# A change to a kernel

A Trainium2 kernel in raw Bass. Each change is traced through the code before it is run; then its result is given, and at the end why.

## The inputs

From the reference program:

~~~python
kernel_name = 'mk_gnn_ffn_d2_gnn_r8_1fa3ff'
~~~

The reference program's inputs, by name, type and shape:

~~~text
x: float32 [3750, 512]
src: int32 [60000]
dst: int32 [60000]
edge_type_8: int32 [60000]
edge_weight: float32 [60000]
L0_gnn_Wfc: float32 [8, 64, 512]
L0_gnn_Wa: float32 [8, 128]
L0_gnn_w1: float32 [256, 512]
L0_gnn_b1: float32 [256]
L0_gnn_w2: float32 [512, 256]
L0_gnn_b2: float32 [512]
L0_gnn_ln_g: float32 [512]
L0_gnn_ln_b: float32 [512]
L0_ffn_gate_weight: float32 [512, 16]
L0_ffn_w1: float32 [16, 512, 512]
L0_ffn_b1: float32 [16, 512]
L0_ffn_w2: float32 [16, 512, 512]
L0_ffn_b2: float32 [16, 512]
L1_gnn_W: float32 [512, 512]
L1_gnn_a_src: float32 [8, 64]
L1_gnn_a_dst: float32 [8, 64]
L1_gnn_et_emb: float32 [8, 8]
L1_gnn_ln_gamma: float32 [512]
L1_gnn_ln_beta: float32 [512]
L1_ffn_Wr: float32 [8, 512]
L1_ffn_br: float32 [8]
L1_ffn_W1: float32 [8, 512, 256]
L1_ffn_b1: float32 [8, 256]
L1_ffn_W2: float32 [8, 256, 512]
L1_ffn_b2: float32 [8, 512]
~~~

## The kernel

This version passes the check below. Parts that the changes do not touch are left out, as marked.

~~~python
from contextlib import ExitStack
import concourse.bass as bass
from concourse import mybir
F32 = mybir.dt.float32
BF16 = mybir.dt.bfloat16
I32 = mybir.dt.int32
ALU = mybir.AluOpType
ACT = mybir.ActivationFunctionType
AX = mybir.AxisListType.X
P = 128
N = 3750
D = 512
KC = D // P
NT = -(-N // P)
NPAD = NT * P
H, DH = 8, 64
E = 60000
CH = 16
GE = 256
J = GE // P
GC = 15
CL = GC * GE
EPAD = CH * CL
NG = EPAD // GE
NGR = -(-E // GE)
SB = 2 * GE
TBLK = 5
HD = D // 2
GS = GC - 2 * TBLK + 1
PB = GC - GS
HELD = GS - 1
SBT = 6
LEAD = 4
DR = 5
PICKS = CH * TBLK
PICKS_BEFORE = (3, 0)
TURNS_AT = ({**{28 + 3 * n: ("d", n) for n in range(10)}, **{58 + 3 * n: ("d", 11 + n) for n in range(4)}, 76: ("d", 10), **{m: ("g", i) for i, m in enumerate((4, 9, 14, 45, 60, 70))}},
            {**{4 + 4 * n: ("d", n) for n in range(10)}, **{44 + 4 * n: ("d", 11 + n) for n in range(4)}, 78: ("d", 10), **{m: ("g", i) for i, m in enumerate((2, 7, 21, 37, 53, 74))}})
OH = 4
HT = NT // 2
STEPS = NGR + NT - 1
OPEN = 4
# ... lines 43 to 48 stand in the diff
WIDE_FROM = 128
WIDE_GROUP = 104
HD = D // 2
GP = NG // 2
WORD = 256
PAD_DST = NPAD - 1
EPS = 1e-5
BIG = 1.0e30
TB = 3
NB = NT // TB
BT = TB * P
DFF0 = 256
E0 = 16
CAP = N // E0 * 2
Q0 = 4
PQ = CAP // Q0
E1, DFF1 = 8, 256
F1 = DFF1 // P
MT = (2 * N + E1 * (P - 1)) // P
NEVER = 9999.0
assert PB == 2 * TBLK - 1 and all(len(a) == GC + GS for a in TURNS_AT) and HT * H <= P and HT * 2 == NT
assert NT % TB == 0 and MT % TB == 0 and NGR < WORD and GP <= P and J == 2 and PQ * Q0 == CAP and NG >= NGR and P * CH * GC * J == EPAD
class Chain:
    def __init__(self, eng, sem):
        self.eng, self.sem, self.base, self.k, self.i, self.per = eng, sem, 0, 0, None, 0
    def enter(self, i, per):
        self.base, self.k, self.i, self.per = self.base + self.k, 0, i, per
    def leave(self, rounds):
        assert self.k == self.per, (self.k, self.per)
        self.base, self.k, self.i = self.base + rounds * self.per, 0, None
    def __call__(self, ins):
        self.k += 1
        ins.then_inc(self.sem, 1)
        if self.i is None:
            self.eng.wait_ge(self.sem, self.base + self.k)
        else:
            self.eng.wait_ge(self.sem, self.i * self.per + (self.base + self.k))
def wait_here(eng, sem, value, passed):
    eng.wait_ge(sem, value)
# ... lines 88 to 92 left out
def setup(k):
    nc = k.nc
    with ExitStack() as ctx:
        sem = lambda n: nc.alloc_semaphore(name="setup_" + n)
# ... lines 97 to 149 left out
def normalise(k, out, t):
    return k.nc.vector.tensor_scalar(out, k.x[:, t, :], k.mv[:, t, 0:1], k.rstd[:, bass.ds(t, 1)], ALU.subtract, ALU.mult)
def front(k, name, layer, I, w_dram, a_src_dram, a_dst_dram):
    nc = k.nc
    slope = 0.01 if layer == 0 else 0.2
    with ExitStack() as ctx:
        sem = lambda n: nc.alloc_semaphore(name=name + n)
# ... lines 157 to 178 left out
        pick_width = lambda b: pick_cols(b).stop - b * SB
        early = sb("early", [P, 2 * S], BF16)
        w = sb("w", [P, KC, D], F32)
        z = sb("z", [P, 2, D], F32)
        hn, a_b = (early[:, n * 2 * 2 * D:(n + 1) * 2 * 2 * D].bitcast(F32).rearrange("p (a d) -> p a d", a=2) for n in range(2))
        late_rows = edge[:, 2, 0:S].bitcast(BF16)
        row_slots = [a.rearrange("p (r n) -> p r n", r=2) for a in (early[:, :], late_rows)]
        onehot = w[:, :, :].rearrange("p c n -> p (c n)").bitcast(BF16).rearrange("p (u a n) -> p u a n", u=OH, a=2)
        masked = z
        hn_t = lambda c, at: (k.alpha[:, at] if c == KC - 1 else edge[:, c, at])
        bounds = edge[:, 0:2, :].rearrange("p a n -> p (a n)").bitcast(BF16).rearrange("p (a n) -> p a n", a=4)
        PREV, NEXT, TO_FIRST, TO_LAST = range(4)
        bn = sb("bn", [P, 2, SBT, 6], F32)
        table = sb("table", [P, 3, NT, H], BF16)
        s_src, s_dst_nodes = sb("s_src", [P, NT, H], F32), sb("s_dst", [P, NT, H], F32)
        room = d[:, KC * D:]
        rest = room[:, 0:NT * H].rearrange("p (t h) -> p t h", h=H)
        by_kind = room[:, NT * H:NT * H + P].rearrange("p (c h) -> p c h", h=H)
        et = room[:, NT * H + P:NT * H + P + H]
        spare = room[:, NT * H + P + H:]
        wa = spare[:, 0:KC * 2 * H].rearrange("p (c n) -> p c n", c=KC)
        incl, std = (spare[:, KC * 2 * H + n * NT:KC * 2 * H + (n + 1) * NT] for n in range(2))
        picked = d[:, (GC - HELD) * GE:]
        g_d = edge[:, 2, S:S + DR * GE].rearrange("p (r j n) -> p r j n", r=DR, j=J)
        cc = sb("cc", [P, 3, 2, CH], F32)
        pen = sb("pen", [P, 3], F32)
        carry = sb("carry", [H, CH + 2], F32)
        carry_sum = sb("carry_sum", [H, CH + 2], F32)
        flags = wide[:, 0:CL].bitcast(BF16).rearrange("p (a n) -> p a n", a=2)
        group_of = w[:, 0:2, 0:STEPS]
        if layer == 0:
            dst_rows = k.columns[0:GP, :, :].rearrange("p n j -> p (n j)")[:, 0:2 * GE].rearrange("p (a n) -> p a n", a=2)
        rows = sb("rows", [H, CH], F32)
        back = sb("back", [P, CH], F32)
        init = sb("init", [P, 1], F32)
        loaded, chain_sem, scan_chain = sem("loaded"), sem("chain"), sem("scan_chain")
        x_padded, x_loaded = sem("x_padded"), [sem(f"x_loaded{b}") for b in range(NT // SBT)]
        lists_loaded, dst_loaded, parts_ready, parts_stored = sem("lists_loaded"), sem("dst_loaded"), sem("parts_ready"), sem("parts_stored")
        filled, table_filled, onehots_made, onehots_used, hist_ready, ranks_ready, first_ready = (
# ... lines 218 to 227 stand in the diff
        onehot_ready, selected, mask_done, block_done = sem("onehot_ready"), sem("selected"), sem("mask_done"), sem("block_done")
        wide_loaded, bounds_ready, bounds_stored, bounds_loaded = (
            sem("wide_loaded"), sem("bounds_ready"), sem("bounds_stored"), sem("bounds_loaded"))
        kinds_loaded, kinds_ready, kinds_spread, mod_read = sem("kinds_loaded"), sem("kinds_ready"), sem("kinds_spread"), sem("mod_read")
        to_pe, from_pe, to_act, from_act = sem("to_pe"), sem("from_pe"), sem("to_act"), sem("from_act")
        back_pe, back_out, back_act = sem("back_pe"), sem("back_out"), sem("back_act")
        rows_loaded, columns_ready, columns_made, wide_read, flags_ready, logs_in, logs_out = (
            sem(n) for n in ("rows_loaded", "columns_ready", "columns_made", "wide_read", "flags_ready", "logs_in", "logs_out"))
        SG = 4
        NSG = -(-NT // SG)
        group_tiles = lambda g: range(g * SG, min(NT, (g + 1) * SG))
        s_t = d[0:2 * H, (GC - HELD) * GE:(GC - HELD) * GE + 2 * SG * P].rearrange("s (u n) -> s u n", u=2)
        s_taken, s_turned = sem("s_taken"), sem("s_turned")
        G0 = PB
        block_cols = lambda g: slice(g * GE, (g + 1) * GE)
        picked_at = lambda i, j: slice((i % HELD * J + j) * P, (i % HELD * J + j + 1) * P)
        sums = [k.ps[n] for n in (7, 2, 3, 4, 1)]
        MP = -(-CL // 512)
        piece = lambda m: slice(m * 512, min(CL, (m + 1) * 512))
        turns_at = TURNS_AT[layer]
        turn_order = [turns_at[m] for m in sorted(turns_at)]
        with nc.Block() as block:
            @block.sync
            def _(sp):
                def load_x(b):
                    rows = I["x"] if layer == 0 else k.x_rows
                    last = NT // SBT - 1
                    full = SBT - 1 if layer == 0 and b == last else SBT
                    sp.dma_start(k.x[:, b * SBT:b * SBT + full, :],
                                 rows[b * SBT * P:(b * SBT + full) * P, :].rearrange("(t p) d -> p t d", p=P)).then_inc(x_loaded[b], 16)
                    if layer == 0 and b == last:
                        sp.wait_ge(x_padded, 1)
                        sp.dma_start(k.x[0:N - (NT - 1) * P, NT - 1, :], rows[(NT - 1) * P:N, :]).then_inc(x_loaded[b], 16)
                load_x(0)
                sp.dma_start(w[:, :, :], w_dram.rearrange("(c p) n -> p c n", p=P)).then_inc(loaded, 16)
                sp.dma_start(a_b[:, 0, :], a_src_dram.partition_broadcast(P)).then_inc(loaded, 16)
                sp.dma_start(a_b[:, 1, :], a_dst_dram.partition_broadcast(P)).then_inc(loaded, 16)
                for b in range(1, NT // SBT):
                    load_x(b)
                if layer == 0:
# ... lines 268 to 270 left out
                    sp.dma_start(k.src_chunks[:, :], I["src_chunks"][:, G0 * J * CH:]).then_inc(lists_loaded, 16)
# ... lines 272 to 284 left out
                    sp.dma_start(et[:, :], I["et_by_kind"]).then_inc(kinds_loaded, 16)
                sp.wait_ge(s_copied, 2)
                sp.dma_start(k.src_scores.rearrange("(t p) h -> p t h", p=P), s_src[:, :, :]).then_inc(s_stored, 16)
                keys, tiles = (a.rearrange("(c f) -> c f", c=CH)[:, 0:S] for a in (k.src_key, k.src_tile))
                def load_rows(c):
                    if c >= 2:
                        sp.wait_ge(onehot_ready, (c - 1) * TBLK)
                    sp.dma_start(row_slots[c % 2][:, 0, :], keys[c].partition_broadcast(P)).then_inc(keys_loaded[c % 2], 16)
                    if c >= 2:
                        sp.wait_ge(mask_done, (c - 1) * TBLK)
                    sp.dma_start(row_slots[c % 2][:, 1, :], tiles[c].partition_broadcast(P)).then_inc(tiles_loaded[c % 2], 16)
                if layer == 1:
                    load_rows(0)
                for n in range(NT):
                    if layer == 0 and n == 4:
                        sp.wait_ge(parts_ready, 1)
                        sp.dma_start(k.src_key.rearrange("(p n) -> p n", p=P), split[:, 0, :]).then_inc(parts_stored, 16)
                        sp.dma_start(k.src_tile.rearrange("(p n) -> p n", p=P), split[:, 1, :]).then_inc(parts_stored, 16)
                    if layer == 0 and n == 10:
                        sp.wait_ge(parts_stored, 32)
                        load_rows(0)
                    sp.wait_ge(z_copied, n + 1)
                    sp.dma_start(k.z_rows.rearrange("(t p) d -> t p d", p=P)[n], z[:, n % 2, :]).then_inc(z_stored[n % 2], 16)
                sp.wait_ge(z_ready, NT)
                load_rows(1)
                load_rows(2)
                load_rows(3)
                if layer == 1:
                    sp.dma_start(bounds, k.run_bounds.rearrange("a p n -> p a n")).then_inc(bounds_loaded, 16)
                for c in range(4, CH):
                    load_rows(c)
                if layer == 0:
                    sp.wait_ge(bounds_ready, 4)
                    sp.dma_start(k.run_bounds.rearrange("a p n -> p a n"), bounds).then_inc(bounds_stored, 16)
            @block.gpsimd
            def _(pool):
                def pick(i):
                    if i >= HELD:
                        pool.wait_ge(turned, turn_order.index(("g", i - HELD)) + 1)
# ... lines 324 to 332 stand in the diff
                    pool.wait_ge(lists_loaded, 32)
                if layer == 0:
                    pool.wait_ge(s_stored, 16)
                else:
                    pool.wait_ge(s_copied, 2)
                for i in range(PICKS_BEFORE[layer]):
                    pick(i)
                if layer == 0:
# ... lines 341 to 348 stand in the diff
                    pick(i)
            @block.vector
            def _(dve):
                v = nc.vector
                chain = Chain(dve, chain_sem)
                def stats(b):
                    dve.wait_ge(x_loaded[b], 32 if layer == 0 and b == NT // SBT - 1 else 16)
                    for j in range(SBT):
                        ins = v.bn_stats(bn[:, b % 2, j, :], k.x[:, b * SBT + j, :])
                    chain(ins)
                    for j in range(SBT):
                        ins = v.bn_aggr(k.mv[:, b * SBT + j, :], bn[:, b % 2, j, :])
                    ins.then_inc(var_ready, 1)
                def norm(b):
                    dve.wait_ge(std_ready, b + 1)
                    chain(v.reciprocal(k.rstd[:, b * SBT:(b + 1) * SBT], std[:, b * SBT:(b + 1) * SBT]))
                    for j in range(SBT):
                        n = b * SBT + j
                        if n >= 2:
                            dve.wait_ge(hn_turned, n - 1)
                        normalise(k, hn[:, n % 2, :], n).then_inc(hn_ready, 1)
                stats(0)
                stats(1)
                norm(0)
                dve.wait_ge(loaded, 48)
                prod = d[:, 0:KC * D].rearrange("p (c n) -> p c n", c=KC)
                for s in range(2):
                    chain(v.tensor_tensor(prod, w[:, :, :], a_b[:, s, :].unsqueeze(1).to_broadcast([P, KC, D]), ALU.mult))
                    ins = v.tensor_reduce(wa[:, :, s * H:(s + 1) * H], prod.rearrange("p c (h d) -> p c h d", h=H), AX, ALU.add)
                    if s == 0:
                        chain(ins)
                ins.then_inc(wa_ready, 1)
                for b in range(1, NT // SBT):
                    if b + 1 < NT // SBT:
                        stats(b + 1)
                    norm(b)
                dve.wait_ge(s_turned, NSG)
                scores = k.ps[5][:, 0:NT * 2 * H].rearrange("p (t s h) -> p t s h", t=NT, s=2)
                v.tensor_copy(s_src[:, :, :], scores[:, :, 0, :]).then_inc(s_copied, 1)
                v.tensor_copy(s_dst_nodes[:, :, :], scores[:, :, 1, :]).then_inc(s_copied, 1)
                dve.wait_ge(s_copied, 2)
# ... lines 390 to 396 left out
                ins.then_inc(table_ready, 1)
# ... lines 398 to 509 left out
            def _(pe):
# ... lines 511 to 517 left out
                def score(g):
# ... lines 519 to 525 left out
                    mm.then_inc(scored, 1)
# ... lines 527 to 539 left out
                def count(b):
                    pe.wait_ge(onehots_made, b + 1)
                    for t in range(TO):
                        mm = nc.tensor.matmul(k.ps[5][:, 0:NT], oh_lo[:, b % 2, t, :], oh_hi[:, b % 2, t, :],
                                              start=(b == 0 and t == 0), stop=(b == NOH - 1 and t == TO - 1))
                    mm.then_inc(onehots_used, 1)
                for n in range(LEAD):
                    turn(n)
                pe.wait_ge(wa_ready, 1)
                for n in range(NT):
                    if n + LEAD < NT:
                        turn(n + LEAD)
                    if n % SG == SG - 1 or n == NT - 1:
                        score(n // SG)
                        if n >= SG:
                            turn_scores(n // SG - 1)
                turn_scores(NSG - 1)
                for n in range(NT):
                    if n >= 2:
                        pe.wait_ge(z_copied, n - 1)
                    for c in range(KC):
                        mm = nc.tensor.matmul(k.ps[3 + n % 2][:, :], hn_t(c, slice(n * P, (n + 1) * P)), w[:, c, :], start=(c == 0), stop=(c == KC - 1))
                    mm.then_inc(z_ready, 1)
                    if layer == 0 and n >= 2:
                        count(n - 2)
                    if layer == 1 and n >= 6 and n % 3 == 0 and n // 3 - 2 < MP:
                        spread_kinds(n // 3 - 2)
                if layer == 0:
                    for b in range(NT - 2, NOH):
                        count(b)
                    pe.wait_ge(hist_ready, 1)
                    nc.tensor.matmul(k.ps[6][:, 0:NT], k.before[:, :], hist, start=True, stop=True)
                    nc.tensor.matmul(k.ps[6][:, P:P + NT], k.ones[:, :], hist, start=True, stop=True).then_inc(ranks_ready, 1)
                    pe.wait_ge(first_ready, 1)
                pe.wait_ge(table_ready, 1)
                pe.wait_ge(z_copied, NT)
                if layer == 1:
                    pe.wait_ge(mod_read, MP)
                parts = table[:, :, :, :].rearrange("p s (a t) h -> p s a (t h)", a=2)
# ... lines 579 to 586 stand in the diff
                        pe.wait_ge(turn_copied, m)
                    for j in range(J):
                        block_in = picked[:, picked_at(n, j)] if kind == "g" else g_d[:, n % DR, j, :]
                        mm = nc.tensor.transpose(k.ps[0][:, j * P:(j + 1) * P], block_in, k.ident[:, :])
                    mm.then_inc(turned, 1)
                for m in range(PICKS + 1):
                    if m < PICKS:
                        pe.wait_ge(onehot_ready, m + 1)
                        if m >= 2:
                            pe.wait_ge(mask_done, m - 1)
                        wide_b = pick_width(m % TBLK)
                        for part in range(3):
                            for half in range(2):
                                mm = nc.tensor.matmul(k.ps[5 + m % 2][0:HT * H, 0:wide_b], parts[:, part, half, :], onehot[:, m % OH, half, 0:wide_b],
                                                      start=(part == 0 and half == 0), stop=(part == 2 and half == 1))
                        mm.then_inc(selected, 1)
                    if m in turns_at:
                        turn_block(turn_order.index(turns_at[m]))
                    if m >= 1:
                        c, b = (m - 1) // TBLK, (m - 1) % TBLK
                        pe.wait_ge(mask_done, m)
                        at = HT * H - c * H
                        nc.tensor.matmul(sums[b][:, 0:pick_width(b)], k.spread[0:HT * H, at:at + P], masked[0:HT * H, (m - 1) % 2, 0:pick_width(b)],
                                         start=(c == 0), stop=(c == CH - 1)).then_inc(block_done, 1)
                if layer == 0:
                    pe.wait_ge(columns_ready, 1)
                    for j in range(J):
                        out = k.ps[5 + j][:, 0:STEPS]
                        for a in range(2):
                            nc.tensor.matmul(out, dst_rows[:, a, j * P:(j + 1) * P], group_of[0:GP, a, :], start=(a == 0), stop=False)
                        mm = nc.tensor.matmul(out, k.ones[0:1, :], base_row[0:1, :], start=False, stop=True)
                    mm.then_inc(columns_made, 1)
            @block.scalar
            def _(act):
                first = k.first_scores[0:EPAD].rearrange("(c g j p) h -> g j p c h", c=CH, g=GC, j=J)
                def root(b):
                    act.wait_ge(var_ready, b + 1)
                    nc.scalar.activation(std[:, b * SBT:(b + 1) * SBT], k.mv[:, b * SBT:(b + 1) * SBT, 1], ACT.Sqrt, bias=k.eps[:, 0:1]).then_inc(std_ready, 1)
                def load_dst(n):
                    for j in range(J):
                        act.dma_start(g_d[:, n % DR, j, :].rearrange("p (c h) -> p c h", c=CH), first[n, j]).then_inc(d_loaded[n % DR], 16)
                def take_scores(g):
                    w_ = len(group_tiles(g)) * P
                    act.wait_ge(scored, g + 1)
                    if g == 0:
                        act.wait_ge(wa_ready, 1)
                    if g >= 2:
                        act.wait_ge(s_turned, g - 1)
                    nc.scalar.copy(s_t[:, g % 2, 0:w_], k.ps[2 + g % 2][0:2 * H, 0:w_]).then_inc(s_taken, 1)
                root(0)
                root(1)
                for n in range(NT):
                    at = slice(n * P, (n + 1) * P)
                    if n % SBT == 0 and n // SBT + 1 < NT // SBT and n > 0:
                        root(n // SBT + 1)
                    act.wait_ge(hn_turned, n + 1)
                    turned_x = k.ps[n % 2].rearrange("p (c n) -> p c n", c=KC)
                    nc.scalar.copy(edge[:, :, at], turned_x[:, 0:KC - 1, :])
                    nc.scalar.copy(k.alpha[:, at], turned_x[:, KC - 1, :]).then_inc(hn_t_ready, 1)
                    if n >= LEAD and (n - LEAD) % SG == SG - 1:
                        take_scores((n - LEAD) // SG)
                for g in range((NT - LEAD) // SG, NSG):
                    take_scores(g)
                for n in range(NT):
                    act.wait_ge(z_ready, n + 1)
                    if n >= 2:
                        act.wait_ge(z_stored[n % 2], 16 * (n // 2))
                    elif layer == 0:
                        act.wait_ge(table_filled, 16)
                    nc.scalar.copy(z[:, n % 2, :], k.ps[3 + n % 2][:, :]).then_inc(z_copied, 1)
                act.wait_ge(z_ready, NT)
                if layer == 0:
                    act.wait_ge(first_ready, 1)
                else:
# ... lines 661 to 667 stand in the diff
                    out = d[:, block_cols(n)] if kind == "d" else e[:, block_cols(G0 + n)]
                    nc.scalar.copy(out, k.ps[0][:, 0:GE]).then_inc(turn_copied, 1)
                    if kind == "d" and n + DR < GC:
                        load_dst(n + DR)
                for b in range(TBLK):
                    act.wait_ge(block_done, (CH - 1) * TBLK + b + 1)
                    nc.scalar.copy(e[:, pick_cols(b)], sums[b][:, 0:pick_width(b)])
        PIECES = 5
        PW = CL // PIECES
        PT = PW // P
        av = k.alpha[:, :].rearrange("p (c g j h) -> p c g j h", c=CH, g=GC, j=J)
        TURNS = GC * J
        TG = 4
        TGS = -(-TURNS // TG)
        TR = 4
        turns_of = lambda u: range(u * TG, min(TURNS, (u + 1) * TG))
        backwards_of, values_of = (False, False, True, False, True), (0, 0, 1, 2, 1)
        ag = av.rearrange("p c g j h -> p (g j) c h")
        def take_back(copy, u):
            own = turns_of(u)
            return copy(ag[:, own.start:own.stop, :, :], k.ps[2 + u % TR][:, 0:len(own) * P].rearrange("p (n c h) -> p n c h", c=CH, h=H))
        with nc.Block() as block:
            @block.sync
            def _(sp):
                sp.wait_ge(bounds_stored if layer == 0 else bounds_loaded, 16)
            @block.vector
            def _(dve):
                v = nc.vector
                chain = Chain(dve, scan_chain)
                turns = [0]
                def scan(out, vals, backwards):
                    step = -1 if backwards else 1
                    near, far = (NEXT, TO_LAST) if backwards else (PREV, TO_FIRST)
                    chain(v.tensor_tensor_scan(out[:, ::step], bounds[:, near, ::step], vals[:, ::step], -BIG, ALU.add, ALU.max))
                    end = out[:, 0:1] if backwards else out[:, CL - 1:CL]
                    v.tensor_scalar(cc[:, int(backwards), 0, :], k.chunk_sel[:, 1:CH + 1], end, None, ALU.mult).then_inc(to_pe, 1)
                    turns[0] += 1
                    dve.wait_ge(from_pe, turns[0])
                    cv = carry[:, 1:CH + 1]
                    chain(v.tensor_copy(rows[:, :], k.ps[0][0:H, CH:2 * CH]))
# ... lines 708 to 817 left out
def aggregate(k, name, layer):
    nc = k.nc
    with ExitStack() as ctx:
        sem = lambda n: nc.alloc_semaphore(name=name + n)
        sb = lambda n, s, d: ctx.enter_context(nc.sbuf_tensor(name + n, s, d))
        zg = sb("zg", [P, SLOTS, J, D], F32)
# ... lines 824 to 830 left out
        gathered = [[sem(f"gathered{r}_{j}") for j in range(J)] for r in range(SLOTS)]
        lanes = k.banks[:, OPEN + 1, 0:P]
        scales = k.banks[:, 6:8, :].rearrange("p b n -> p (b n)")
        slot = lambda g: (g + 1) % SLOTS
# ... lines 835 to 845 left out
        with nc.Block() as block:
# ... lines 847 to 850 left out
                def begin(t):
                    if layer == 0:
                        nc.scalar.copy(bank(t), k.zero_bf[:, 0:1].to_broadcast([P, D])).then_inc(zeroed, 1)
                    else:
                        nc.scalar.activation(bank(t), k.x[:, t, :], ACT.Identity, bias=shift[:, t:t + 1], scale=k.rstd[:, t:t + 1]).then_inc(zeroed, 1)
                def moments(t):
                    chain(nc.scalar.activation(k.res_shift[:, t:t + 1], total[:, t:t + 1], ACT.Copy, scale=-1.0 / D))
                    chain(nc.scalar.activation(bank(t), k.acc_all[:, t, :], ACT.Square, bias=k.res_shift[:, t:t + 1], accum_out=squares[:, t:t + 1]))
                if layer == 0:
                    act.sem_inc(zeroed, OPEN)
                else:
                    act.wait_ge(shift_ready, 1)
                    act.wait_ge(cleared, 1)
                    for t in range(OPEN):
                        begin(t)
                for t in range(NT):
                    if t < NT - 1:
                        act.wait_ge(summed, act.value_load(k.tile_end[0:1, t:t + 1], min_val=1, max_val=STEPS))
                    else:
                        act.wait_ge(summed, STEPS)
                    sums = dict(accum_out=total[:, t:t + 1]) if layer == 1 else {}
                    nc.scalar.activation(k.acc_all[:, t, :], bank(t), ACT.Copy, **sums).then_inc(evicted, 1)
                    act.wait_ge(evicted, t + 1)
                    if layer == 1:
                        moments(t)
                    if t + OPEN < NT:
                        begin(t + OPEN)
                if layer == 1:
                    nc.scalar.activation(squares, squares, ACT.Sqrt, bias=k.eps[:, 0:1], scale=1.0 / D).then_inc(std_ready, 1)
            @block.gpsimd
            def _(pool):
                for g in range(NGR):
                    r = slot(g)
                    if g >= SLOTS:
                        pool.wait_ge(slot_free, g - SLOTS + 1)
                    for j in range(J):
                        n = g * J + j
                        pool.indirect_dma_start(zg[:, r, j, :], None, k.z_rows[:, :],
                                                bass.IndirectOffsetOnAxis(k.src_groups[:, n:n + 1], 0)).then_inc(gathered[r][j], 16)
# ... lines 890 to 895 stand in the diff
            def _(dve):
                v = nc.vector
                def load_scales(b):
                    g, wide = b * SCALE_BLOCK, min(SCALE_BLOCK, NGR - b * SCALE_BLOCK) * J * H
                    at = g % SCALE_RING * J * H
                    return v.tensor_copy(scales[:, at:at + wide], k.alpha[:, g * J * H:g * J * H + wide]).then_inc(scales_ready, 1)
                def make_onehot(n):
                    if onehot_before(n) >= 0:
                        dve.wait_ge(summed, onehot_before(n) + 1)
                    v.tensor_tensor(onehot_at(n), lanes.unsqueeze(1).to_broadcast([P, J, P]), bcast_last(k.columns[:, n, :], P),
                                    ALU.is_equal).then_inc(onehot_ready, 1)
                if layer == 1:
                    v.scalar_tensor_tensor(shift, k.mv[:, :, 0], -1.0, k.rstd[:, :], ALU.mult, ALU.mult).then_inc(shift_ready, 1)
                v.tensor_copy(lanes, k.iota).then_inc(lanes_copied, 1)
                load_scales(0)
                dve.wait_ge(lanes_copied, 1)
                made = 0
                for g in range(NGR):
                    upto = min(STEPS, g + min(look(g), 3 + 3 * g))
                    for n in range(made, upto):
                        make_onehot(n)
                    made = upto
                    if g % SCALE_BLOCK == 0:
                        dve.wait_ge(scales_ready, g // SCALE_BLOCK + 1)
                    if g % SCALE_BLOCK == SCALE_BLOCK // 2 and g + SCALE_BLOCK // 2 < NGR:
                        load_scales(g // SCALE_BLOCK + 1)
                    for j in range(J):
                        dve.wait_ge(gathered[slot(g)][j], (g // SLOTS + 1) * 16)
                    z = zg[:, slot(g), :, :].rearrange("p j (h d) -> p (j h) d", h=H)
                    at = g % SCALE_RING * J * H
                    v.tensor_tensor(z, z, bcast_last(scales[:, at:at + J * H], DH), ALU.mult).then_inc(msg_ready, 1)
                for n in range(made, STEPS):
                    make_onehot(n)
                if layer == 1:
                    dve.wait_ge(std_ready, 1)
                    v.reciprocal(k.res_rstd, squares).then_inc(inverse_ready, 1)
                    dve.wait_ge(inverse_ready, 1)
                    v.tensor_tensor(k.res_shift[:, :], k.res_shift[:, :], k.res_rstd, ALU.mult)
            @block.tensor
            def _(pe):
# ... lines 936 to 942 left out
                def places(group, tile):
                    return nc.snap(group & (SLOTS - 1), [mybir.EngineType.PE]), nc.snap(tile & (OPEN - 1), [mybir.EngineType.PE])
                group, tile = word(0)
                at, bank = places(group, tile)
                for n in range(STEPS):
# ... lines 948 to 950 left out
                    for j in range(J):
                        mm = nc.tensor.matmul(k.banks[:, bass.ds(bank, 1), :].rearrange("p a n -> p (a n)"), onehot_at(n)[:, j, :],
                                              zg[:, bass.ds(at, 1), j, :].rearrange("p a n -> p (a n)"), start=False, stop=True, skip_group_check=True)
# ... lines 954 to 998 left out
def finish_layer0(k, I):
    nc = k.nc
    name = "fin0_"
    with ExitStack() as ctx:
        sem = lambda n: nc.alloc_semaphore(name=name + n)
# ... lines 1004 to 1027 left out
        y_turned, x_turned, h_ready, h_done, o_ready, o_read, x_ready, xn_ready, scored, x_stored, xn_stored = (
            sem(n) for n in ("y_turned", "x_turned", "h_ready", "h_done", "o_ready", "o_read", "x_ready", "xn_ready", "scored", "x_stored", "xn_stored"))
        with nc.Block() as block:
# ... lines 1031 to 1083 left out
            def _(act):
# ... lines 1085 to 1114 left out
                for n in range(NB):
# ... lines 1116 to 1126 left out
                    if n >= 1:
                        if n >= 2:
                            act.wait_ge(scored, n - 1)
# ... lines 1130 to 1140 left out
                act.wait_ge(scored, NB - 1)
                take(x_turned, NB - 1, x_t, at)
            @block.tensor
            def _(pe):
# ... lines 1145 to 1172 left out
                def logits(n, at):
# ... lines 1174 to 1178 left out
                    mm.then_inc(scored, 1)
# ... lines 1180 to 1205 left out
def finish_layer1(k, I):
    nc = k.nc
    name = "fin1_"
    with ExitStack() as ctx:
        sem = lambda n: nc.alloc_semaphore(name=name + n)
# ... lines 1211 to 1219 left out
        loaded, x_stored, chain_sem, hn_ready, x_ready, xn_ready, x_turned, turn_copied, scored = (
            sem(n) for n in ("loaded", "x_stored", "chain", "hn_ready", "x_ready", "xn_ready", "x_turned",
                             "turn_copied", "scored"))
        moments_ready, std2_ready = sem("moments_ready"), sem("std2_ready")
        std2 = sb("std2", [P, TB], F32)
        with nc.Block() as block:
# ... lines 1226 to 1255 left out
            def _(act):
# ... lines 1257 to 1261 left out
                def take(n):
                    if n > 0:
                        act.wait_ge(scored, n)
# ... lines 1265 to 1285 left out
            def _(pe):
                pe.wait_ge(loaded, 48)
                for n in range(NB):
# ... lines 1289 to 1300 left out
                    mm.then_inc(scored, 1)
def choose_tokens(k, I):
    nc = k.nc
    name = "choose_"
    with ExitStack() as ctx:
        sem = lambda n: nc.alloc_semaphore(name=name + n)
# ... lines 1307 to 1343 left out
        with nc.Block() as block:
# ... lines 1345 to 1353 left out
            def _(dve):
# ... lines 1355 to 1383 left out
                with dve.Fori(0, 15) as b:
                    chain.enter(b, per)
                    bits = step_bits[:, bass.ds(b, 1), :].rearrange("p a d -> p (a d)")
                    low = step_bits[:, bass.ds(b, 1), 0:1].rearrange("p a d -> p (a d)")
# ... lines 1388 to 1466 left out
def experts0(k, I):
# ... lines 1468 to 1471 left out
    with ExitStack() as ctx:
        sem = lambda n: nc.alloc_semaphore(name=name + n)
# ... lines 1474 to 1487 left out
        gathered = [sem(f"gathered{u}") for u in range(U)]
# ... lines 1489 to 1494 left out
        b1_col = lambda e, f: b1[:, :, :].rearrange("p e f -> p (e f)")[:, bass.ds(e * F + f, 1)]
        gate_col = lambda e, q: k.slot_gate[:, :, :].rearrange("p e q -> p (e q)")[:, bass.ds(e * Q0 + q, 1)]
        tokens = k.slot_token[:, :, :].rearrange("p e q -> p (e q)")
        gates = k.slot_gate[:, :, :].rearrange("p e q -> p (e q)")
        with nc.Block() as block:
# ... lines 1500 to 1510 left out
            def _(pool):
                def gather(n, u):
                    wait_here(pool, gather_tok_ready, n + 1, passed)
                    for q in range(Q0):
                        pool.indirect_dma_start(xg[:, u, q, :], None, k.hn_rows[:, :],
                                                bass.IndirectOffsetOnAxis(gather_tok[:, u, q:q + 1], 0)).then_inc(gathered[u], 16)
                def body(i, last):
                    for u in range(U):
# ... lines 1519 to 1522 left out
                        for q in range(Q0):
                            pool.indirect_dma_start(k.x_rows[:, :], bass.IndirectOffsetOnAxis(add_tok[:, u, q:q + 1], 0),
# ... lines 1525 to 1533 left out
            def _(dve):
                v = nc.vector
                chain = Chain(dve, chain_sem)
                def place_list(n, b):
                    at = k.place[:, :, :].rearrange("p e t -> p (e t)")[:, bass.ds(n * NT, NT)]
                    v.tensor_tensor(placed[:, b], bcast_last(at, PQ), k.iota_bf[:, 0:PQ].unsqueeze(1).to_broadcast([P, NT, PQ]),
                                    ALU.is_equal).then_inc(placed_ready, 1)
                def read_list(n, b):
                    dve.wait_ge(list_copied, n + 1)
                    at = bass.ds(n * Q0, Q0)
# ... lines 1544 to 1547 left out
                def body(i, lists, last):
                    for u in range(U):
# ... lines 1550 to 1554 left out
                        v.tensor_copy(add_tok[:, u, :], tokens[:, bass.ds(e * Q0, Q0)]).then_inc(add_tok_ready, 1)
                        dve.wait_ge(w_loaded[u], i * 48 + 48)
                        for q in range(Q0):
                            dve.wait_ge(y_ready, i * (U * Q0) + (u * Q0 + q + 1))
                            if q == 0 and not last:
                                v.tensor_copy(gather_tok[:, u, :], tokens[:, bass.ds(e * Q0 + U * Q0, Q0)]).then_inc(gather_tok_ready, 1)
# ... lines 1561 to 1609 left out
            def _(pe):
                def turn(n, u, i, h_count):
                    pe.wait_ge(gathered[u], i * (16 * Q0) + 16 * Q0)
# ... lines 1613 to 1620 left out
                def sum_list(n, bank, b):
                    pe.wait_ge(placed_ready, n + 1)
                    for t in range(NT):
                        mm = nc.tensor.matmul(k.ps[bank][0:PQ, 0:Q0 * 5], placed[:, b, t, :],
                                              k.by_quarter[:, bass.ds(n, 1), t, :, :].rearrange("p a q f -> p (a q f)"),
# ... lines 1626 to 1666 left out
def route1(k, I):
    nc = k.nc
    name = "route1_"
    with ExitStack() as ctx:
        sem = lambda n: nc.alloc_semaphore(name=name + n)
# ... lines 1672 to 1837 left out
def experts1(k, I):
    nc = k.nc
    name = "exp1_"
    with ExitStack() as ctx:
        sem = lambda n: nc.alloc_semaphore(name=name + n)
# ... lines 1843 to 1851 left out
        turned, x_t_ready, g_ready, h_ready, gelu_done, h_turned, h_t_ready, y_ready, y_done, gate_ready, y_scaled, landed, passed = (
            sem(n) for n in ("turned", "x_t_ready", "g_ready", "h_ready", "gelu_done", "h_turned", "h_t_ready",
                             "y_ready", "y_done", "gate_ready", "y_scaled", "landed", "passed"))
# ... lines 1855 to 1857 left out
        with nc.Block() as block:
            @block.sync
            def _(sp):
                sp.sem_inc(landed, TB)
                with sp.Fori(0, R) as i:
                    for j in range(TB):
                        sp.wait_ge(added[j], i * 16 + 16)
                        sp.sem_inc(landed, 1)
            @block.gpsimd
            def _(pool):
                def gather(n):
                    pool.indirect_dma_start(xin[:, n % TB, :], None, k.routed_rows[:, :],
                                            bass.IndirectOffsetOnAxis(k.slot_tokens[:, n:n + 1], 0)).then_inc(x_loaded[n % TB], 16)
                def scatter(n):
                    wait_here(pool, landed, pool.value_load(k.scatter_after[0:1, n:n + 1], min_val=TB, max_val=MT + TB), passed)
                    pool.wait_ge(y_scaled, TB + n + 1)
                    pool.indirect_dma_start(k.out[:, :], bass.IndirectOffsetOnAxis(k.slot_rows[:, n:n + 1], 0),
# ... lines 1875 to 1884 left out
            def _(dve):
# ... lines 1886 to 1892 left out
                def body(i, last):
                    expert = [dve.value_load(k.tile_expert[0:1, bass.ds(i * TB + j, 1)], min_val=0, max_val=E1 - 1) for j in range(TB)]
                    for j in range(TB):
                        dve.wait_ge(g_ready, i * TB + (j + 1 + TB))
                        v.tensor_tensor(h[:, j, :], k.ps[3 + j][:, 0:DFF1], b1[:, bass.ds(expert[j], 1), :].rearrange("p a n -> p (a n)"),
# ... lines 1898 to 1902 left out
                    for j in range(TB):
                        ins = v.tensor_copy(gate[:, j:j + 1], gates[:, j, bass.ds(expert[j], 1)])
# ... lines 1905 to 1908 left out
                    for j in range(TB):
                        dve.wait_ge(y_ready, i * TB + (j + 1))
                        dve.wait_ge(landed, i * TB + (j + 1))
                        v.tensor_tensor(y[:, j, :], k.ps[3 + j][:, :], b2[:, bass.ds(expert[j], 1), :].rearrange("p a n -> p (a n)"),
# ... lines 1913 to 1930 left out
            def _(pe):
# ... lines 1932 to 1938 left out
                def body(i, last):
                    expert = [pe.value_load(k.tile_expert[0:1, bass.ds(i * TB + j, 1)], min_val=0, max_val=E1 - 1) for j in range(TB)]
                    for j in range(TB):
                        pe.wait_ge(x_t_ready, i * TB + (j + 1 + TB))
                        pe.wait_ge(y_done, i * TB + (j + 1))
                        for c in range(KC):
                            mm = nc.tensor.matmul(k.ps[3 + j][:, 0:DFF1], x_t[:, j, c, :], w1[:, bass.ds(expert[j], 1), c, :].rearrange("p a n -> p (a n)"),
# ... lines 1946 to 1954 left out
                    for j in range(TB):
                        pe.wait_ge(h_t_ready, i * TB + (j + 1))
                        for f in range(F1):
                            mm = nc.tensor.matmul(k.ps[3 + j][:, :], h_t[:, j, f, :], w2[:, bass.ds(expert[j], 1), f, :].rearrange("p a n -> p (a n)"),
# ... lines 1959 to 1979 left out
def build(nc, I, out):
    k = Core()
    k.nc = nc
    with ExitStack() as ctx:
# ... lines 1984 to 2000 left out
        k.before = sb("before", [P, P], F32)
# ... lines 2002 to 2023 left out
        k.src_chunks = sb("src_chunks", [P, GS * J * CH], I32)
# ... lines 2025 to 2051 left out
def kernel(**inputs):
# ... lines 2053 to 2061 left out
    arrays = {
        "x": a["x"],
        "src_groups": by_group(src), "src_chunks": by_chunk(src), "dst_groups": by_group(dst),
# ... lines 2065 to 2082 left out
    I = {n: nc.dram_tensor("in_" + n, v.shape, mb.dt.from_np(v.dtype), kind="ExternalInput").ap() for n, v in arrays.items()}
# ... lines 2084 to 2087 left out
~~~

## The check

Each version is built for the chip and then run in the instruction-level simulator with its race detector on. The run must end, and the outputs must be finite and agree with the reference within bounds. A version can fail by a data race, a semaphore race, a deadlock, NaN or inf, wrong values, a read of memory that it has not written, or a refusal by the build. The simulator fills memory that was never written with NaN and refuses most reads of bytes that still belong to an earlier tile.

## Change 1, to the kernel above

~~~diff
--- before.py
+++ after.py
@@ -43,6 +43,8 @@
 SCALE_BLOCK = 16
 SCALE_RING = 64
 SLOTS = 8
+UNDER_WAY = 2
+SCORES_UNDER_WAY = 4
 LOOK = NT - SLOTS
 RING = LOOK + 5
 WIDE = RING + 7
@@ -218,10 +220,11 @@
             sem("filled"), sem("table_filled"), sem("onehots_made"), sem("onehots_used"), sem("hist_ready"), sem("ranks_ready"), sem("first_ready"))
         var_ready, std_ready, hn_ready, hn_turned, hn_t_ready = (
             sem("var_ready"), sem("std_ready"), sem("hn_ready"), sem("hn_turned"), sem("hn_t_ready"))
-        wa_ready, scored, s_copied, s_stored, scattered, table_ready = (
-            sem("wa_ready"), sem("scored"), sem("s_copied"), sem("s_stored"), sem("scattered"), sem("table_ready"))
+        wa_ready, scored, s_copied, s_stored, table_ready = (
+            sem("wa_ready"), sem("scored"), sem("s_copied"), sem("s_stored"), sem("table_ready"))
+        scattered = [sem(f"scattered{n}") for n in range(SCORES_UNDER_WAY)]
         z_ready, z_copied, z_stored = sem("z_ready"), sem("z_copied"), [sem(f"z_stored{u}") for u in range(2)]
-        gathered = [sem(f"gathered{n}") for n in range(GS * J)]
+        gathered = [sem(f"gathered{n}") for n in range(SCORES_UNDER_WAY)]
         turned, turn_copied = sem("turned"), sem("turn_copied")
         d_loaded = [sem(f"d_loaded{r}") for r in range(DR)]
         keys_loaded, tiles_loaded = ([sem(f"{n}_loaded{u}") for u in range(2)] for n in ("keys", "tiles"))
@@ -324,9 +327,11 @@
                     for j in range(J):
                         for c in range(CH):
                             n = (i * J + j) * CH + c
+                            if n >= SCORES_UNDER_WAY:
+                                pool.wait_ge(gathered[n % SCORES_UNDER_WAY], n // SCORES_UNDER_WAY * 16)
                             at = picked_at(i, j).start + c * H
                             pool.indirect_dma_start(picked[:, at:at + H], None, k.src_scores[:, :],
-                                                    bass.IndirectOffsetOnAxis(k.src_chunks[:, n:n + 1], 0)).then_inc(gathered[i * J + j], 16)
+                                                    bass.IndirectOffsetOnAxis(k.src_chunks[:, n:n + 1], 0)).then_inc(gathered[n % SCORES_UNDER_WAY], 16)
                 if layer == 0:
                     nc.gpsimd.memset(k.x[:, NT - 1, :], 0.0).then_inc(x_padded, 1)
                     nc.gpsimd.memset(z[:, :, :], -BIG).then_inc(filled, 1)
@@ -341,8 +346,10 @@
                     pool.wait_ge(first_ready, 1)
                     pool.wait_ge(table_filled, 16)
                 for n in range(NT):
+                    if n >= SCORES_UNDER_WAY:
+                        pool.wait_ge(scattered[n % SCORES_UNDER_WAY], n // SCORES_UNDER_WAY * 16)
                     pool.indirect_dma_start(k.first_scores[:, :], bass.IndirectOffsetOnAxis(k.first_edge[:, n:n + 1], 0),
-                                            s_dst_nodes[:, n, :], None).then_inc(scattered, 16)
+                                            s_dst_nodes[:, n, :], None).then_inc(scattered[n % SCORES_UNDER_WAY], 16)
                 if layer == 1:
                     pool.wait_ge(s_stored, 16)
                 for i in range(PICKS_BEFORE[layer], GS):
@@ -579,8 +586,8 @@
                 def turn_block(m):
                     kind, n = turn_order[m]
                     if kind == "g":
-                        for j in range(J):
-                            pe.wait_ge(gathered[n * J + j], 16 * CH)
+                        for landed in gathered:
+                            pe.wait_ge(landed, (n + 1) * J * CH // SCORES_UNDER_WAY * 16)
                     else:
                         pe.wait_ge(d_loaded[n % DR], (n // DR + 1) * 32)
                     if m >= 1:
@@ -661,7 +668,8 @@
                     act.wait_ge(mod_read, MP)
                 for m, (kind, n) in enumerate(turn_order):
                     if (kind, n) == ("d", 0):
-                        act.wait_ge(scattered, 16 * NT)
+                        for r in range(SCORES_UNDER_WAY):
+                            act.wait_ge(scattered[r], len(range(r, NT, SCORES_UNDER_WAY)) * 16)
                         for r in range(DR):
                             load_dst(r)
                     act.wait_ge(turned, m + 1)
@@ -890,6 +898,8 @@
             @block.sync
             def _(sp):
                 for n in range(NGR - SLOTS):
+                    landed = n + SLOTS - UNDER_WAY
+                    sp.wait_ge(gathered[slot(landed)][0], (landed // SLOTS + 1) * 16)
                     sp.wait_ge(summed, sp.value_load(k.group_freed[0:1, n:n + 1], min_val=1, max_val=STEPS))
                     sp.sem_inc(slot_free, 1)
             @block.vector
~~~

### Trace

1. The diff, in order.
 - Constants: `UNDER_WAY = 2`, `SCORES_UNDER_WAY = 4`.
 - `front` semaphores: `scattered` goes from one to a list of 4, `gathered` from GS*J to 4.
 - `pick` (Pool): a wait from n = 4 on, and the increment moves to `gathered[n % 4]`. Buffers are `picked` and `src_scores`.
 - Scatter loop (Pool): a wait from n = 4 on, increment on `scattered[n % 4]`. Buffers are `first_scores` and `s_dst_nodes`.
 - `turn_block` (PE): a "g" block waits on all four `gathered`.
 - Scalar: `("d", 0)` waits on all four `scattered`.
 - `aggregate` sync block: a wait on `gathered[slot(landed)][0]` before the `summed` wait.

2. Constants. GC = 15 and TBLK = 5, so GS = 15 - 10 + 1 = 6, PB = 9, HELD = 5. J = 2, CH = 16, NT = 30, NGR = ceil(60000/256) = 235, SLOTS = 8. `pick` therefore runs i = 0..5 with n = 0..191, 32 gathers per i. The old list held 12 semaphores and the new one 4. Names such as `scattered0` are fresh under the layer's prefix; the scalar `scattered` name has gone. Among printed lines, only the Pool scatter and the Scalar wait use it, and both are rewritten as lists.

3. Pick counts. n = 0..3 issue without a new wait. n = 4 waits `gathered[0]` >= 4//4*16 = 16, met by n = 0 alone. n = 5 waits `gathered[1]` >= 16, met by n = 1. A middle trip, n = 96 (first of i = 3): `gathered[0]` >= 24*16 = 384; 24 earlier gathers used it (0, 4, ..., 92). The last, n = 191: `gathered[3]` >= 47*16 = 752, after 47 earlier uses (3..187). Final value is 768 on each.

4. Can the increments of two DMAs on one semaphore mix, so that a wait passes on partial counts? The Trainium skill's DMA page warns that two transfers in flight sharing a semaphore can fill each other's count. Here the Pool waits for the full earlier total on r before issuing the next gather on r, so at most one is outstanding per semaphore. Every multiple of 16 means a complete prefix. The layer 0 split (i = 0..2, then scatters, then i = 3..5) keeps n continuous, 95 to 96. The waiting is on the issuing engine itself.

5. `turn_block`. For ("g", n) the target is (n+1)*2*16//4*16 = 128(n+1). n = 0: 128, i.e. 8 gathers per semaphore; 4*8 = 32 is exactly pick 0. n = 2: 384, 24 each, 96 in all. n = 5: 768, all 192. Since CH is divisible by 4, each block contributes evenly. By step 4 the count 128(n+1) on every r means all gathers of picks 0..n have landed. Later gathers only raise it, and nothing printed lowers it.

6. Does asking for earlier picks as well add a cycle? Sorted turns give g blocks in index order in both layers (4, 9, 14, 45, 60, 70; 2, 7, 21, 37, 53, 74), so a later g never precedes an earlier one. Pick 5 waits `turned` for ("g", 0), index 0 in both orders, value 1. g0 needs only pick 0. Layer 0: picks 0-2 need only `s_stored` and the lists; g0..g2 come before d0, and g3 at m = 45 needs pick 3 after the scatters. Layer 1: the order is g0, d0, g1; Pool performs all scatters, then waits `s_stored`, then picks, none of which needs a turn before pick 5. PE stalls at g0 until pick 0 lands, and Pool does not wait on PE there. No cycle.

7. Slot reuse of `picked`. Pick 5 lands in slot 0 (5 % 5), behind the `turned` wait after the transpose of g0. Scalar also writes d blocks 10..14 over those five slots. In layer 0, d11 at m = 58 follows g1 at 9, d12 at 61 follows g2 at 14, d13 at 64 follows g3 at 45, d14 at 67 follows g4 at 60, and d10 at 76 follows g5 at 70. Layer 1: d11 at 44 follows g1 at 7, d12 at 48 follows g2 at 21, d13 at 52 follows g3 at 37, d14 at 56 follows g4 at 53, d10 at 78 follows g5 at 74. Scalar waits `turned`, which follows PE's full gather waits; each overwritten gather has landed.

8. Scatters. n = 4 waits `scattered[0]` >= 16; n = 29 waits `scattered[1]` >= 7*16 = 112, after uses 1, 5, ..., 25, seven of them. Scalar waits len(range(r, 30, 4))*16: r = 0 and 1 give 8 (128), r = 2 and 3 give 7 (112). Sum 8+8+7+7 = 30, so every scatter lands before `load_dst` reads `first`. Before the change one semaphore carried all thirty; the total meant the same. The scatters need `first_ready` and `table_filled` in layer 0; neither printed wait refers to a later Pool action, and the `-BIG` memset `filled` is issued earlier on Pool.

9. `aggregate`, sync loop. n runs 0..226; landed = n + 6, 6..232, inside 235. `slot(6)` = 7, target 16. n = 1: group 7, slot 0, target (7//8+1)*16 = 16, and slot 0's first use is indeed group 7. n = 2: group 8, slot 1, target 32; slot 1 serves groups 0 and 8. n = 226: group 232, slot 1, target 30*16 = 480, the thirtieth use.

10. Could that wait block for ever? Pool issues group n+6 when `slot_free` >= n+6-8+1 = n-1, which sync has given by the end of its iteration n-2. For n = 0 or 1 the group is below 8 and needs no slot. So group n+6 is issuable before iteration n waits, independent of `summed` at n. Consumption by DVE and PE does not wait on sync except through gathers already issued.

11. Could a later gather meet the sync wait in place of the intended one? Group g+8 uses the same semaphore and needs `slot_free` >= g+1, given in iteration g; sync waits for group g in iteration g-6, earlier in its own program. Only j = 0 is awaited, but data use still goes through DVE's waits on both j, and freeing still goes through `summed`. The new wait only delays.

12. Weighing. No on-chip buffer grows, no operand changes form, and semaphores become fewer. The riskiest access is PE's transpose read of `picked` behind four shared semaphores; `pool.wait_ge(gathered[n % SCORES_UNDER_WAY], n // SCORES_UNDER_WAY * 16)` makes each count a complete prefix. Remaining doubt lies in left-out lines that might use an old name. The forecast is a pass.

Verdict before the run: it passes the check (chance of passing: 91 in 100).

### Result

The version passed the check.

## Why change 1 passed

A near version failed with a semaphore race:

~~~text
SemaphoreRace: Pool (I-304) waits for semaphore $135 front0_gathered0 >= 16, which can be met by Pool (I-292) (incremented it to 16) and also by Pool (I-301) (incremented it to 64): on hardware the wait may pass after either.
~~~

From that version to this one (the hunks that bear on the fault; one other is left out):

~~~diff
--- before.py
+++ after.py
@@ -221,8 +221,9 @@
         var_ready, std_ready, hn_ready, hn_turned, hn_t_ready = (
             sem("var_ready"), sem("std_ready"), sem("hn_ready"), sem("hn_turned"), sem("hn_t_ready"))
-        wa_ready, scored, s_copied, s_stored, scattered, table_ready = (
-            sem("wa_ready"), sem("scored"), sem("s_copied"), sem("s_stored"), sem("scattered"), sem("table_ready"))
+        wa_ready, scored, s_copied, s_stored, table_ready = (
+            sem("wa_ready"), sem("scored"), sem("s_copied"), sem("s_stored"), sem("table_ready"))
+        scattered = [sem(f"scattered{n}") for n in range(SCORES_UNDER_WAY)]
         z_ready, z_copied, z_stored = sem("z_ready"), sem("z_copied"), [sem(f"z_stored{u}") for u in range(2)]
-        gathered = [sem(f"gathered{n}") for n in range(GS * J)]
+        gathered = [sem(f"gathered{n}") for n in range(SCORES_UNDER_WAY)]
         turned, turn_copied = sem("turned"), sem("turn_copied")
         d_loaded = [sem(f"d_loaded{r}") for r in range(DR)]
@@ -328,9 +329,8 @@
                             n = (i * J + j) * CH + c
                             if n >= SCORES_UNDER_WAY:
-                                landed = n - SCORES_UNDER_WAY
-                                pool.wait_ge(gathered[landed // CH], (landed % CH + 1) * 16)
+                                pool.wait_ge(gathered[n % SCORES_UNDER_WAY], n // SCORES_UNDER_WAY * 16)
                             at = picked_at(i, j).start + c * H
                             pool.indirect_dma_start(picked[:, at:at + H], None, k.src_scores[:, :],
-                                                    bass.IndirectOffsetOnAxis(k.src_chunks[:, n:n + 1], 0)).then_inc(gathered[i * J + j], 16)
+                                                    bass.IndirectOffsetOnAxis(k.src_chunks[:, n:n + 1], 0)).then_inc(gathered[n % SCORES_UNDER_WAY], 16)
                 if layer == 0:
                     nc.gpsimd.memset(k.x[:, NT - 1, :], 0.0).then_inc(x_padded, 1)
@@ -348,7 +348,7 @@
                 for n in range(NT):
                     if n >= SCORES_UNDER_WAY:
-                        pool.wait_ge(scattered, (n - SCORES_UNDER_WAY + 1) * 16)
+                        pool.wait_ge(scattered[n % SCORES_UNDER_WAY], n // SCORES_UNDER_WAY * 16)
                     pool.indirect_dma_start(k.first_scores[:, :], bass.IndirectOffsetOnAxis(k.first_edge[:, n:n + 1], 0),
-                                            s_dst_nodes[:, n, :], None).then_inc(scattered, 16)
+                                            s_dst_nodes[:, n, :], None).then_inc(scattered[n % SCORES_UNDER_WAY], 16)
                 if layer == 1:
                     pool.wait_ge(s_stored, 16)
@@ -587,6 +587,6 @@
                     kind, n = turn_order[m]
                     if kind == "g":
-                        for j in range(J):
-                            pe.wait_ge(gathered[n * J + j], 16 * CH)
+                        for landed in gathered:
+                            pe.wait_ge(landed, (n + 1) * J * CH // SCORES_UNDER_WAY * 16)
                     else:
                         pe.wait_ge(d_loaded[n % DR], (n // DR + 1) * 32)
~~~

The weak spot is the throttle in `pick`. Up to four indirect gathers are meant to be in flight, and the Pool waits on their completions.

In the near version all 16 gathers of one (i, j) shared a semaphore, with `then_inc(gathered[i * J + j], 16)` and a wait for `(landed % CH + 1) * 16`. Gathers n = 0..3 were all outstanding on `front0_gathered0` when n = 4 waited for 16. The message says that I-292 (to 16) or I-301 (to 64) could meet that wait. I-292 and I-301 are likely the first and fourth of those gathers.

The rule comes from the message, and the Trainium skill's DMA page agrees: DMAs in flight together need a semaphore each when a wait asks for less than their full total, since their increments mix.

Here `pool.wait_ge(gathered[n % SCORES_UNDER_WAY], n // SCORES_UNDER_WAY * 16)` demands every earlier gather on that semaphore before the next one is issued on it. One is outstanding, so each multiple of 16 has one meaning. `turn_block` recounts to 128(n+1) on each of the four.

The scatter loop had the same sharing on the single `scattered`; no run with that sharing alone is shown, and it is cured the same way.

On a chip. No chip run of this version is shown, and a pass in the simulator leaves that open.

The trace in hindsight. The forecast was right. Step 4 decided it: one DMA outstanding per semaphore, so a wait cannot be met by another's increments. That is the near version's fault, closed by the right line. Recounted: 47*16 = 752 for n = 191, 128(n+1) per block up to 768, scatter totals 8+8+7+7 = 30, and group 232 as the thirtieth use of slot 1 (480). Step 8 rests partly on left-out lines for what raises `first_ready`, and step 12 kept a doubt about old names in left-out lines; the pass settles both. Step 11 closed the same question for the `aggregate` wait, and the pass agrees.

To carry over. When a throttle keeps several DMAs in flight, check that no two outstanding ones increment the semaphore it waits on, unless the wait asks for the full total of all that are outstanding on it, and then recount the consumers' totals for each semaphore.
